# A change to a kernel

A Trainium2 kernel in raw Bass. Each change is traced through the code before it is run; then its result is given, and at the end why.

## The inputs

From the reference program:

~~~python
kernel_name = 'mk_gnn_resnorm_d1_gnn_r64_a62aba'
_drawn_inputs = setup_inputs
def setup_inputs(seed: int=0):
    np.random.seed(seed)
    _w = jnp.asarray
    def _rec_inputs():
        import jax
        import jax.numpy as jnp
        _gk = jax.random.key(seed)
        x = -0.0003713 + 1 * jax.random.normal(jax.random.fold_in(_gk, 1), (100000, 128), jnp.float32)
        src = jax.random.randint(jax.random.fold_in(_gk, 2), (50000,), 0, 100000, jnp.int32)
        dst = jnp.minimum((100000 * jax.random.uniform(jax.random.fold_in(_gk, 3), (50000,)) ** 2.0).astype(jnp.int32), 99999)
        _o = jnp.argsort(dst, stable=True)
        src = src[_o]
        dst = dst[_o]
        edge_attr_64 = 0.000155561 + 1.00019 * jax.random.normal(jax.random.fold_in(_gk, 11), (50000, 64), jnp.float32)
        return (x, src, dst, edge_attr_64)
    x, src, dst, edge_attr_64 = _rec_inputs()
    def _L0_gnn_setup():
        import jax, jax.numpy as jnp
        import numpy as np
        N, E, D, ED = (100000, 9375, 128, 64)
        RMS_EPS = 1.1920929e-07
        DEG_POWER = 0.5
        key = jax.random.key(seed)
        ks = jax.random.split(key, 12)
        s = 0.05
        return {'x': jax.random.normal(ks[0], (N, D), jnp.float32), 'edge_index': jax.random.randint(ks[1], (2, E), 0, N, jnp.int32), 'edge_attr': jax.random.normal(ks[2], (E, ED), jnp.float32), 'W1n': jax.random.normal(ks[3], (D, D), jnp.float32) * s, 'b1n': jnp.zeros((D,), jnp.float32), 'W2n': jax.random.normal(ks[4], (D, D), jnp.float32) * s, 'b2n': jnp.zeros((D,), jnp.float32), 'W1e': jax.random.normal(ks[5], (ED, D), jnp.float32) * s, 'b1e': jnp.zeros((D,), jnp.float32), 'W2e': jax.random.normal(ks[6], (D, D), jnp.float32) * s, 'b2e': jnp.zeros((D,), jnp.float32), 'gin_eps': jnp.float32(0.0), 'rms_w': jnp.ones((D,), jnp.float32)}
    _L0_gnn_all = _L0_gnn_setup()
    _L0_gnn_in = {k: v for k, v in _L0_gnn_all.items() if k in ('W1n', 'b1n', 'W2n', 'b2n', 'W1e', 'b1e', 'W2e', 'b2e', 'gin_eps', 'rms_w')}
    del _L0_gnn_all
    return {'x': x, 'src': src, 'dst': dst, 'edge_attr_64': edge_attr_64, 'L0_gnn_W1n': _L0_gnn_in['W1n'], 'L0_gnn_b1n': _L0_gnn_in['b1n'], 'L0_gnn_W2n': _L0_gnn_in['W2n'], 'L0_gnn_b2n': _L0_gnn_in['b2n'], 'L0_gnn_W1e': _L0_gnn_in['W1e'], 'L0_gnn_b1e': _L0_gnn_in['b1e'], 'L0_gnn_W2e': _L0_gnn_in['W2e'], 'L0_gnn_b2e': _L0_gnn_in['b2e'], 'L0_gnn_gin_eps': _L0_gnn_in['gin_eps'], 'L0_gnn_rms_w': _L0_gnn_in['rms_w']}
def setup_inputs(seed=0):
    import zlib
    import numpy as np
    out = dict(_drawn_inputs(seed))
    spreads = {'L0_gnn_b1n': (0.0, 0.413),
     'L0_gnn_b2n': (0.0, 0.1),
     'L0_gnn_b1e': (0.0, 2.0),
     'L0_gnn_b2e': (0.0, 2.0),
     'L0_gnn_rms_w': (1.0, 0.2)}
    factors = {'edge_attr_64': 6.833, 'L0_gnn_W1e': 6.826, 'L0_gnn_W2e': 5.415}
    for name, (base, spread) in spreads.items():
        noise = np.random.default_rng([zlib.crc32(name.encode()), seed]).standard_normal(out[name].shape)
        drawn = base * np.exp(spread * noise) if base else spread * noise
        out[name] = jnp.asarray(drawn.astype(out[name].dtype))
    for name, factor in factors.items():
        out[name] = (out[name] * factor).astype(out[name].dtype)
    return out
~~~

## The kernel

This version passes the check below. Parts that the changes do not touch are left out, as marked.

~~~python
import concourse.bass as bass
from concourse import mybir
from contextlib import ExitStack
class Count:
    def __init__(self, i, per, base):
        self.i, self.per, self.base = i, per, base
    def __add__(self, k):
        return Count(self.i, self.per, self.base + k)
    def __sub__(self, k):
        return Count(self.i, self.per, self.base - k)
    def __mul__(self, k):
        return Count(self.i, self.per * k, self.base * k)
# ... lines 13 to 17 left out
def build(nc, x, src, dst, edge_attr, W1n, b1n, W2n, b2n, W1e, b1e, W2e, b2e, gin_eps, rms_w, out):
    f32 = mybir.dt.float32
    bf16 = mybir.dt.bfloat16
    f16 = mybir.dt.float16
    i32 = mybir.dt.int32
    ALU = mybir.AluOpType
    ACT = mybir.ActivationFunctionType
    P = 128
    N, D = x.shape
    E, ED = edge_attr.shape
    RMS_EPS = 1.1920929e-07
    LN_EPS = 1e-05
    TB = 4
    W = TB * P
    TILES = -(-E // P)
    BATCHES = -(-TILES // TB)
    BATCHES += BATCHES % 2
    FULL = E // P
    REST = E - FULL * P
# ... lines 37 to 43 stand in the diff
    HIGH += HIGH % 2
    HCH = -(-HIGH // P)
    DIGIT = 2048
    assert E < 65504
    NPP = N // P
    NREM = N - NPP * P
    BN = 16
    SPB = BN // TB
    BLOCKS = -(-(NPP + 1) // BN)
    LASTC = NPP - (BLOCKS - 1) * BN
# ... lines 54 to 56 left out
    agg_d = nc.dram_tensor("agg_scratch", (N, D), f32)
    high_d = nc.dram_tensor("src_high_scratch", (CH * P * P,), f16)
    seg_d = nc.dram_tensor("segment_number_scratch", (CH * P * P,), bf16)
    agg_rows = agg_d[:, :]
    with ExitStack() as ctx:
        def sb(name, shape, dt=f32):
            return ctx.enter_context(nc.sbuf_tensor(name, shape, dt))
        def sem(name):
            return ctx.enter_context(nc.semaphore(name))
        def sems(name, n):
            return [sem(f"{name}{i}") for i in range(n)]
        ident = sb("ident", [P, P])
        iota_i = sb("iota_i", [P, HIGH], i32)
        iota_h = sb("iota_h", [P, HIGH], f16)
        gidx_i = sb("gidx_i", [P, CH, P], i32)
        gidx = sb("gidx", [P, CH, P])
        high_i = sb("high_i", [P, HCH], i32)
        high_no = sb("high_no", [P, HCH])
        ones = sb("ones", [P, P])
        ones_b = sb("ones_b", [P, P], bf16)
        xn = sb("xn", [P, XR, BN, D])
        on = sb("on", [P, 2, BN, D])
        w1e = sb("w1e", [ED, D])
        w2e = sb("w2e", [D, D])
        w1n = sb("w1n", [D, D])
        w2n = sb("w2n", [D, D])
        b1e_c = sb("b1e_c", [D, 1])
        b1n_c = sb("b1n_c", [D, 1])
        rms_b = sb("rms_b", [P, D])
        eps1 = sb("eps1", [P, 1])
# ... lines 87 to 98 stand in the diff
        seg_b = sb("seg_b", [P, CH, P], bf16)
        listing = early.enter_context(ExitStack())
        def sb(name, shape, dt=f32):
            return listing.enter_context(nc.sbuf_tensor(name, shape, dt))
        src_r = sb("src_r", [P, CH, P], i32)
        dst_r = sb("dst_r", [P, CH, P], i32)
        nxt_r = sb("nxt_r", [P, CH, P], i32)
        prv_r = sb("prv_r", [P, CH, P], i32)
        hi_r = sb("hi_r", [P, CH, P], i32)
        lo_r = sb("lo_r", [P, CH, P], i32)
        src_hi_r = sb("src_hi_r", [P, CH, P], i32)
        src_lo_r = sb("src_lo_r", [P, CH, P], i32)
        rows = [sb(f"rows{k}", [P, CH, P]) for k in range(COLS)]
        dst_f = sb("dst_f", [P, CH, P])
        nxt_f = sb("nxt_f", [P, CH, P])
        prv_f = sb("prv_f", [P, CH, P])
        new_f = sb("new_f", [P, CH, P])
        fst_f = sb("fst_f", [P, CH, P])
        open_row = sb("open_row", [1, CH * P + 1])
        open_in = sb("open_in", [1, CH * P])
        open_col = sb("open_col", [P, CH])
        listing.close()
# ... lines 121 to 126 stand in the diff
        sums_t = sb("sums_t", [P, HCH, P])
# ... lines 128 to 143 stand in the diff
        same = sb("same", [P, 2, TB, P])
        carry = sb("carry", [P, 2, TB, P])
        sums = sb("sums", [P, 2, D])
        scaled = sb("scaled", [P, 2, TB, D])
        early.close()
        def sb(name, shape, dt=f32):
            return persistent.enter_context(nc.sbuf_tensor(name, shape, dt))
        ag = sb("ag", [P, AR, BN, D])
        comb = sb("comb", [P, 2, TB, D])
        cT = sb("cT", [P, 2, W])
        hn = sb("hn", [P, 2, W])
        res = sb("res", [P, 2, TB, D])
        rw = sb("rw", [P, 4, TB, D])
        yn = sb("yn", [P, 2, TB, D])
        squares = sb("squares", [P, 4, TB - 1, D])
        last_squares = sb("last_squares", [P, 4, D])
# ... lines 160 to 164 left out
        dev = sb("dev", [P, 4, TB, D])
# ... lines 166 to 168 left out
        ps = [ctx.enter_context(nc.psum_tensor(f"bank{i}", [P, 512], f32)) for i in range(8)]
        zero_set = sem("zero_set")
        consts = sem("consts")
        ident_s = sem("ident_s")
        pads_set = sem("pads_set")
# ... lines 174 to 179 stand in the diff
        pchain = sem("pchain")
        lasts_ready = sem("lasts_ready")
# ... lines 182 to 194 stand in the diff
        cnt_ready = sem("cnt_ready")
        cnt_turned = sem("cnt_turned")
        digits_ready = sem("digits_ready")
        high_out = sem("high_out")
        ea_in = sems("ea_in", 2)
        segq_in = sems("segq_in", 2)
        xs_in = sems("xs_in", XS)
        highq_in = sems("highq_in", 2)
        picks_ready = sem("picks_ready")
        counts_picked = sem("counts_picked")
# ... lines 205 to 207 left out
        ds_ready = sem("ds_ready")
# ... lines 209 to 220 left out
        scaled_ready = sem("scaled_ready")
# ... lines 222 to 251 left out
        def at(n):
            return n.value() if isinstance(n, Count) else n
        def need(eng, s, value):
            if not (isinstance(value, int) and value <= 0):
                eng.wait_ge(s, at(value))
        def apart(eng, passed):
            eng.sem_inc(passed, 1)
# ... lines 259 to 273 left out
        ZERO_COLS = 2 * BN
        ZERO_DMAS = -(-NPP // ZERO_COLS) + 1
        ROW_DMAS = 14
        WEIGHTS = 8
        def index_rows(eng, tile, a, off):
            lo = 1 if off < 0 else 0
            n = 0
            if off < 0:
                eng.dma_start(tile[0:1, 0, 1:P], a[0:P - 1].rearrange("(o c) -> o c", o=1)).then_inc(rows_in, 16)
                eng.dma_start(tile[1:P, 0, :], a[P + off:P * P + off].rearrange("(p c) -> p c", c=P)).then_inc(rows_in, 16)
                n += 2
            span = P * P * (CH - 1)
            eng.dma_start(tile[:, lo:CH - 1, :],
                          a[lo * P * P + off:span + off].rearrange("(k p c) -> p k c", p=P, c=P)).then_inc(rows_in, 16)
            more = FULL - P * (CH - 1)
            eng.dma_start(tile[0:more, CH - 1, :],
                          a[span + off:FULL * P + off].rearrange("(p c) -> p c", c=P)).then_inc(rows_in, 16)
            eng.dma_start(tile[more:more + 1, CH - 1, 0:REST - off],
                          a[FULL * P + off:E].rearrange("(o c) -> o c", o=1)).then_inc(rows_in, 16)
            return n + 3
        x_main = x[0:NPP * P, :].rearrange("(p i) d -> p i d", p=P)
        ag_main = agg_d[0:NPP * P, :].rearrange("(p i) d -> p i d", p=P)
        out_main = out[0:NPP * P, :].rearrange("(p i) d -> p i d", p=P)
        @block.sync
        def _(sp):
            sp.wait_ge(pads_set, 4)
            for tile, a, off in ((dst_r, dst, 0), (nxt_r, dst, 1)):
                index_rows(sp, tile, a, off)
            for o, i in ((w1e[:, :], W1e), (w2e[:, :], W2e), (w1n[:, :], W1n), (w2n[:, :], W2n),
                         (b1e_c[:, :], b1e.rearrange("(p o) -> p o", o=1)),
                         (b1n_c[:, :], b1n.rearrange("(p o) -> p o", o=1)),
# ... lines 305 to 312 stand in the diff
            def high_load(b, s):
                need(sp, picks_ready, b - 1)
                apart(sp, sp_passed)
                sp.dma_start(highq[:, s, :],
                             high_d[bass.ds(at(b * W), W)].rearrange("(o c) -> o c", o=1).partition_broadcast(P)
                             ).then_inc(highq_in[s], 16)
            def edge_loads(b, u):
                s = u % 2
                need(sp, eaT_done, b - 1)
                apart(sp, sp_passed)
                if isinstance(b, int) and b * W + W > E:
                    whole = FULL - b * TB
                    sp.dma_start(ea[:, s, 0:whole, :],
                                 edge_attr[b * W:FULL * P, :].rearrange("(j p) d -> p j d", p=P)).then_inc(ea_in[s], 16)
                    sp.dma_start(ea[0:REST, s, whole, :], edge_attr[FULL * P:E, :]).then_inc(ea_in[s], 16)
                else:
                    sp.dma_start(ea[:, s, :, :],
                                 edge_attr[bass.ds(at(b * W), W), :].rearrange("(j p) d -> p j d", p=P)).then_inc(ea_in[s], 16)
                need(sp, masks_ready, b - 1)
                apart(sp, sp_passed)
                sp.dma_start(segq[:, s, :],
                             seg_d[bass.ds(at(b * W), W)].rearrange("(o c) -> o c", o=1).partition_broadcast(P)
# ... lines 335 to 339 left out
            run(sp, BATCHES, 2, edge_loads, peel=2)
            def load_block(tile, slot, whole, view, B, landed):
                if isinstance(B, int) and B == BLOCKS - 1:
                    sp.dma_start(tile[:, slot, 0:LASTC, :], view[:, B * BN:NPP, :]).then_inc(landed, 16)
                    sp.dma_start(tile[0:NREM, slot, LASTC, :], whole[NPP * P:N, :]).then_inc(landed, 16)
                else:
                    sp.dma_start(tile[:, slot, :, :], view[:, bass.ds(at(B * BN), BN), :]).then_inc(landed, 16)
            for B in range(XR):
                load_block(xn, B, x, x_main, B, xn_in[B])
            for s in range(2):
                sp.wait_ge(scattered[s], 16 * TB * (BATCHES // 2))
            def node_block(B, u):
                if live(B, BLOCKS):
                    need(sp, comb_ready, (B - AR + 1) * SPB)
                    load_block(ag, u % AR, agg_d, ag_main, B, ag_in[u % AR])
                    if not isinstance(B, int) or B >= XR:
                        sp.wait_ge(y_ready, at((B - XR + 1) * SPB))
                        load_block(xn, u % XR, x, x_main, B, xn_in[u % XR])
                C, o = B - XR, (u - XR) % 2
                if live(C, BLOCKS):
                    need(sp, fin_ready, (C + 1) * SPB)
                    if isinstance(C, int) and C == BLOCKS - 1:
                        sp.dma_start(out_main[:, C * BN:NPP, :], on[:, o, 0:LASTC, :]).then_inc(out_sent[o], 16)
                        sp.dma_start(out[NPP * P:N, :], on[0:NREM, o, LASTC, :]).then_inc(out_sent[o], 16)
                    else:
                        sp.dma_start(out_main[:, bass.ds(at(C * BN), BN), :], on[:, o, :, :]).then_inc(out_sent[o], 16)
            run(sp, BLOCKS, XR, node_block, tail=XR)
            for o in range(2):
                blocks = len(range(o, BLOCKS, 2))
                sp.wait_ge(out_sent[o], 16 * (blocks + int((BLOCKS - 1) % 2 == o)))
        @block.gpsimd
# ... lines 371 to 377 stand in the diff
                               pattern=[[-1, P]], channel_multiplier=1).then_inc(ident_s, 1)
            pool.iota(iota_i[:, :], pattern=[[1, HIGH]], base=0, channel_multiplier=0).then_inc(consts, 1)
            pool.iota(gidx_i[:, :, :], pattern=[[P * P, CH], [1, P]], base=0, channel_multiplier=P).then_inc(consts, 1)
            pool.iota(high_i[:, :], pattern=[[P, HCH]], base=0, channel_multiplier=1).then_inc(consts, 1)
            pool.memset(ones[:, :], 1.0).then_inc(consts, 1)
# ... lines 383 to 388 stand in the diff
                apart(pool, pool_passed)
                for j in range(TB):
                    pool.indirect_dma_start(out=xs[:, u, j, :], out_offset=None, in_=x,
                                            in_offset=bass.IndirectOffsetOnAxis(ap=gat_i[:, u, j:j + 1], axis=0)
                                            ).then_inc(xs_in[u], 16)
            def scatter(b, u):
                s = u % 2
                if isinstance(b, int) and b == 0:
                    pool.wait_ge(agg_zeroed, ZERO_DMAS * 16)
                pool.wait_ge(sidx_ready, at(b + 1))
                for j in range(TB):
                    pool.wait_ge(scaled_ready, at(b * TB + j + 1))
                    apart(pool, pool_passed)
                    pool.indirect_dma_start(out=agg_rows,
                                            out_offset=bass.IndirectOffsetOnAxis(ap=sca_i[:, u, j:j + 1], axis=0),
                                            in_=scaled[:, s, j, :], in_offset=None,
                                            bounds_check=N - 1, oob_is_err=False).then_inc(scattered[s], 16)
            def gather_scatter(b, u):
                scatter(b, u)
                if live(b + XS, BATCHES):
                    gather(b + XS, u)
            for b in range(XS):
                gather(b, b)
            run(pool, BATCHES, XS, gather_scatter, peel=1)
            def node_step(n, u):
                m, s = n - 5, (u - 5) % 4
                if live(m, STEPS):
                    pool.wait_ge(res_ready, at(m + 1))
                    need(pool, y_ready, m - 3)
                    pool.tensor_tensor(rw[:, s, :, :], res[:, s % 2, :, :],
                                       rms_b[:, :].unsqueeze(1).to_broadcast([P, TB, D]), ALU.mult).then_inc(rw_ready, 1)
                m, s = n - 8, (u - 8) % 4
                if live(m, STEPS):
                    pool.wait_ge(mean_ready, at(m + 1))
                    need(pool, fin_ready, m - 3)
                    pool.tensor_tensor(dev[:, s, :, :], yn[:, s % 2, :, :],
                                       neg_mean[:, s % 2, :].unsqueeze(2).to_broadcast([P, TB, D]),
                                       ALU.add).then_inc(dev_ready, 1)
                m, s = n - 11, (u - 11) % 4
                if live(m, STEPS):
# ... lines 429 to 433 left out
                    pool.tensor_tensor(on[:, o, h:h + TB, :], dev[:, s, :, :],
                                       vrt[:, s % 2, :].unsqueeze(2).to_broadcast([P, TB, D]),
                                       ALU.mult).then_inc(fin_ready, 1)
            run(pool, STEPS, SPB * XR, node_step, tail=11)
        @block.scalar
        def _(act):
            for k, b2 in ((0, b2e), (1, b2n)):
                act.dma_start(bias_f[:, k, :], b2.rearrange("(o d) -> o d", o=1).partition_broadcast(P)
                              ).then_inc(bias_in, 16)
            act.wait_ge(pads_set, 4)
# ... lines 444 to 461 stand in the diff
                s = u % 2
                need(act, counted, b - 1)
                for j in range(TB):
                    act.activation(steps[:, s, j, :], iota_h[:, 0:P], ACT.Sign,
                                   bias=cols[STEP][:, bass.ds(at(b * TB + j), 1)]).then_inc(steps_ready, 1)
            run(act, BATCHES, 2, count_step)
            def tile_out(b, u, j):
                s = u % 2
                t = b * TB + j
# ... lines 471 to 479 stand in the diff
                    act.wait_ge(eaT_done, at(b + 1))
                    need(act, h_done, b - 1)
                    act.activation(eaT[:, s, :], ps[2][0:ED, :], ACT.Copy).then_inc(eaT_ready, 1)
                if live(b - 1, BATCHES):
                    tile_out(b - 1, u - 1, 0)
                if live(b, BATCHES):
                    act.wait_ge(deg_ready, at(b + 1))
                    need(act, masks_ready, b - 1)
                    act.activation(ds[:, s, :], deg[:, s, :], ACT.Sqrt).then_inc(ds_ready, 1)
                    act.wait_ge(h_done, at(b + 1))
                    need(act, m_done, b - 1)
                    act.activation(he[:, s, :], ps[3][:, :], ACT.Relu, bias=b1e_c[:, 0:1]).then_inc(h_ready, 1)
                if live(b - 1, BATCHES):
                    for j in range(1, TB):
                        tile_out(b - 1, u - 1, j)
            run(act, BATCHES, 2, edge_step, tail=1, peel=1)
            def node_step(n, u):
                m, s = n - 7, (u - 7) % 2
                if live(m, STEPS):
                    act.wait_ge(rin_ready, at(m + 1))
                    need(act, y_ready, m - 1)
                    act.activation(rrt[:, s, :], rin[:, s, :], ACT.Sqrt).then_inc(rrt_ready, 1)
                m, s = n - 2, (u - 2) % 2
                if live(m, STEPS):
                    act.wait_ge(cT_done, at(m + 1))
                    need(act, hn_done, m - 1)
                    act.activation(cT[:, s, :], ps[s][:, :], ACT.Copy).then_inc(cT_ready, 1)
                m, s = n - 3, (u - 3) % 2
                if live(m, STEPS):
                    act.wait_ge(hn_done, at(m + 1))
                    need(act, o_done, m - 1)
                    act.activation(hn[:, s, :], ps[2 + s][:, :], ACT.Relu, bias=b1n_c[:, 0:1]).then_inc(hn_ready, 1)
                m, s = n - 11, (u - 11) % 2
                if live(m, STEPS):
                    act.wait_ge(vin_ready, at(m + 1))
                    need(act, fin_ready, m - 1)
                    act.activation(vrt[:, s, :], vin[:, s, :], ACT.Sqrt).then_inc(vrt_ready, 1)
# ... lines 517 to 532 left out
            run(act, STEPS, SPB * XR, node_step, tail=11)
        @block.vector
        def _(dve):
            done = [0]
            def link(ins):
# ... lines 538 to 574 stand in the diff
            link(dve.scalar_tensor_tensor(fst_f[:, :, :], gidx[:, :, :], 1.0, new_f[:, :, :], ALU.add, ALU.mult))
            for k in range(CH):
                dve.tensor_tensor_scan(rows[SEG][:, k, :], ones[:, :], new_f[:, k, :], 0.0, ALU.mult, ALU.add)
                last = dve.tensor_tensor_scan(prv_f[:, k, :], ones[:, :], fst_f[:, k, :], 0.0, ALU.mult, ALU.max)
            link(last)
            last = dve.tensor_copy(seg_b[:, :, :], rows[SEG][:, :, :])
            dve.tensor_copy(open_col[:, :], prv_f[:, :, P - 1]).then_inc(lasts_ready, 1)
# ... lines 582 to 603 stand in the diff
                s = u % 2
                need(dve, counted, b - 1)
                for j in range(TB):
                    dve.tensor_scalar(oh_hi[:, s, j, :], iota_h[:, :], cols[HI][:, bass.ds(at(b * TB + j), 1)], None,
                                      ALU.is_equal).then_inc(high_hot, 1)
            run(dve, BATCHES, 2, count_step)
# ... lines 610 to 615 stand in the diff
            link(dve.tensor_copy(sums_flat[:, 512:HCH * P], ps[5][:, 0:HCH * P - 512]))
            dve.tensor_tensor(cnt2[:, :, 0], sums_t[:, :, 0], sums_t[:, :, P - 1], ALU.add)
            link(dve.tensor_tensor(cnt2[:, :, 1:P], sums_t[:, :, 1:P], sums_t[:, :, 0:P - 1], ALU.subtract))
            link(dve.tensor_scalar(cnt_i[:, :], cnt2[:, :, :].rearrange("p c l -> p (c l)"), 0.5, None, ALU.mult))
# ... lines 620 to 634 stand in the diff
                                                    ps[s][:, j * P:(j + 1) * P], ALU.is_equal, ALU.mult,
                                                    accum_out=deg[:, s, j:j + 1])
                last.then_inc(deg_picked, 1)
                dve.wait_ge(deg_picked, at(b + 1))
                dve.tensor_scalar(deg[:, s, :], deg[:, s, :], 1.0, None, ALU.max).then_inc(deg_floored, 1)
                dve.wait_ge(deg_floored, at(b + 1))
                dve.reciprocal(deg[:, s, :], deg[:, s, :]).then_inc(deg_ready, 1)
            def edge_step(b, u):
                s = u % 2
                need(dve, scattered[s], (b // 2 - XS // 2 + 1) * 16 * TB)
                dve.tensor_copy(sca_i[:, u, :], cols[SCAT][:, bass.ds(at(b * TB), TB)]).then_inc(sidx_ready, 1)
                dve.wait_ge(segq_in[s], at((b // 2 + 1) * 16))
                need(dve, tile_summed, (b - 1) * TB)
                dve.tensor_scalar(carry[:, s, :, :].rearrange("p j c -> p (j c)"), segq[:, s, :], 0.0,
                                  ident[:, P - 1:P], ALU.is_equal, ALU.mult)
                dve.wait_ge(ds_ready, at(b + 1))
                for j in range(TB):
                    last = dve.tensor_scalar(same[:, s, j, :], segq[:, s, j * P:(j + 1) * P],
                                             cols[SEG][:, bass.ds(at(b * TB + j), 1)], ds[:, s, j:j + 1],
                                             ALU.is_equal, ALU.mult)
                last.then_inc(masks_ready, 1)
                if live(b + 2, BATCHES):
                    pick_columns(b + 2, s)
                dve.wait_ge(xs_in[u], at((b // XS + 1) * 16 * TB))
                dve.wait_ge(m_done, at(b + 1))
                dve.tensor_tensor(msg[:, s, :, :].rearrange("p j d -> p (j d)"), ps[4 + s][:, :],
                                  xs[:, u, :, :].rearrange("p j d -> p (j d)"), ALU.add).then_inc(msg_ready, 1)
                if live(b + XS, BATCHES):
                    dve.tensor_copy(gat_i[:, u, :], cols[SRC][:, bass.ds(at((b + XS) * TB), TB)]
# ... lines 664 to 673 stand in the diff
                    dve.wait_ge(res_ready, at(m + 1))
                    need(dve, rin_sum, m - 1)
                    dve.scalar_tensor_tensor(last_squares[:, s, :], res[:, s, TB - 1, :], 1.0, res[:, s, TB - 1, :],
                                             ALU.mult, ALU.mult, accum_out=ssq[:, s, TB - 1:TB]).then_inc(ssq_last, 1)
                m, s, r = n - 10, (u - 10) % 2, (u - 10) % 4
                if live(m, STEPS):
                    dve.wait_ge(dev_ready, at(m + 1))
                    need(dve, vin_sum, m - 1)
                    dve.scalar_tensor_tensor(last_squares[:, 2 + s, :], dev[:, r, TB - 1, :], 1.0, dev[:, r, TB - 1, :],
                                             ALU.mult, ALU.mult, accum_out=var_sum[:, s, TB - 1:TB]
                                             ).then_inc(var_last, 1)
                m, s = n - 7, (u - 7) % 4
                if live(m, STEPS):
# ... lines 687 to 690 left out
                    for j in range(TB):
                        last = dve.scalar_tensor_tensor(yn[:, s % 2, j, :], rw[:, s, j, :], rrt[:, s % 2, j:j + 1],
                                                        xn[:, xsl, h + j, :], ALU.mult, ALU.add,
# ... lines 694 to 696 left out
                if live(m, STEPS):
# ... lines 698 to 700 left out
                    dve.tensor_scalar(rin[:, s, :], ssq[:, s, :], 1.0 / D, RMS_EPS, ALU.mult, ALU.add
                                      ).then_inc(rin_sum, 1)
                m, s = n - 10, (u - 10) % 2
                if live(m, STEPS):
# ... lines 705 to 707 left out
                    dve.tensor_scalar(vin[:, s, :], var_sum[:, s, :], 1.0 / D, LN_EPS, ALU.mult, ALU.add
                                      ).then_inc(vin_sum, 1)
                s = u % 2
                if live(n, STEPS):
# ... lines 712 to 715 left out
                    dve.scalar_tensor_tensor(comb[:, s, :, :], xn[:, xsl, h:h + TB, :], eps1[:, 0:1],
                                             ag[:, asl, h:h + TB, :], ALU.mult, ALU.add).then_inc(comb_ready, 1)
                m, s = n - 6, (u - 6) % 2
                if live(m, STEPS):
                    dve.wait_ge(rin_sum, at(m + 1))
                    dve.reciprocal(rin[:, s, :], rin[:, s, :]).then_inc(rin_ready, 1)
                m, s = n - 10, (u - 10) % 2
                if live(m, STEPS):
                    dve.wait_ge(vin_sum, at(m + 1))
                    dve.reciprocal(vin[:, s, :], vin[:, s, :]).then_inc(vin_ready, 1)
                m, s = n - 7, (u - 7) % 2
                if live(m, STEPS):
                    dve.wait_ge(y_ready, at(m + 1))
                    need(dve, dev_ready, m - 1)
                    dve.tensor_scalar(neg_mean[:, s, :], ysum[:, s, :], -1.0 / D, None,
                                      ALU.mult).then_inc(mean_ready, 1)
                m, s = n - 4, (u - 4) % 2
                if live(m, STEPS):
# ... lines 734 to 737 left out
                    need(dve, rw_ready, m - 1)
                    dve.tensor_tensor(res[:, s, :, :].rearrange("p j d -> p (j d)"), ps[4 + s][:, :],
                                      xn[:, xsl, h:h + TB, :].rearrange("p j d -> p (j d)"),
                                      ALU.add).then_inc(res_ready, 1)
# ... lines 742 to 764 stand in the diff
                    pe.wait_ge(high_hot, at(b * TB + j + 1))
                    pe.wait_ge(steps_ready, at(b * TB + j + 1))
                    first = isinstance(b, int) and b == 0 and j == 0
                    end = isinstance(b, int) and b == BATCHES - 1 and j == TB - 1
                    pe.matmul(ps[0][:, :], steps[:, s, j, :], oh_hi[:, s, j, 0:512], start=first, stop=end)
                    last = pe.matmul(ps[1][:, 0:HIGH - 512], steps[:, s, j, :], oh_hi[:, s, j, 512:HIGH],
# ... lines 771 to 773 left out
            pe.wait_ge(cnt_ready, 1)
            pe.wait_ge(cols_ready, COLS)
            for c in range(HCH):
                last = pe.transpose(ps[4 + c // 4][:, (c % 4) * P:(c % 4 + 1) * P], cnt[:, c * P:(c + 1) * P],
# ... lines 778 to 783 stand in the diff
                    pe.wait_ge(picks_ready, at(b + 1))
                    need(pe, deg_picked, b - 1)
                for c in range(HCH):
                    for d in range(2):
                        last = pe.matmul(ps[s][:, j * P:(j + 1) * P], picks[:, s, c, j * P:(j + 1) * P],
                                         digits[:, d, c * P:(c + 1) * P], start=c + d == 0,
                                         stop=c == HCH - 1 and d == 1)
                if j == TB - 1:
                    last.then_inc(counts_picked, 1)
            def tile_sum(b, u, j):
# ... lines 794 to 798 left out
                need(pe, scaled_ready, t - 1)
                first = isinstance(t, int) and t == 0
                last = pe.matmul(ps[6 + j % 2][:, 0:D], same[:, s, j, :], msg[:, s, j, :], start=True, stop=first)
                if not first:
                    pe.wait_ge(sums_ready, at(t))
                    last = pe.matmul(ps[6 + j % 2][:, 0:D], carry[:, s, j, :], sums[:, (j - 1) % 2, :],
                                     start=False, stop=True)
                last.then_inc(tile_summed, 1)
            def edge_step(b, u):
                s = u % 2
                if live(b, BATCHES):
                    loads = (b // 2 + 1) * 16 + (16 if isinstance(b, int) and b * W + W > E else 0)
# ... lines 811 to 813 left out
                    for j in range(TB):
                        last = pe.transpose(ps[2][0:ED, j * P:(j + 1) * P], ea[:, s, j, :], ident[:, :])
# ... lines 816 to 820 left out
                if live(b, BATCHES):
                    pe.wait_ge(eaT_ready, at(b + 1))
                    need(pe, h_ready, b)
                    pe.matmul(ps[3][:, :], w1e[:, :], eaT[:, s, :], start=True, stop=True).then_inc(h_done, 1)
# ... lines 825 to 828 left out
                if live(b, BATCHES):
                    need(pe, msg_ready, b - 1)
                    pe.matmul(ps[4 + s][:, :], ones_b[:, :], bias[:, 0, :, :].rearrange("p j d -> p (j d)"),
# ... lines 832 to 848 left out
            def node_step(n, u):
# ... lines 850 to 867 left out
                if live(m, STEPS):
                    pe.wait_ge(cT_ready, at(m + 1))
                    need(pe, hn_ready, m - 1)
                    pe.matmul(ps[2 + s][:, :], w1n[:, :], cT[:, s, :], start=True, stop=True).then_inc(hn_done, 1)
# ... lines 872 to 890 left out
~~~

## The check

Each version is built for the chip and then run in the instruction-level simulator with its race detector on. The run must end, and the outputs must be finite and agree with the reference within bounds. A version can fail by a data race, a semaphore race, a deadlock, NaN or inf, wrong values, a read of memory that it has not written, or a refusal by the build. The simulator fills memory that was never written with NaN and refuses most reads of bytes that still belong to an earlier tile. The race detector takes semaphore waits and drains, with what follows from them, as order. Queue order serves between TensorE's matmuls and transposes, except in the row-tile case below; on another engine it does not order a compute instruction's write after an earlier compute instruction's read, whatever the distance. It also counts as data races, when nothing orders them, two engines on one PSUM bank and 32-partition quadrant, reads included; two matmuls from different row tiles of one tiling mode into one bank and quadrant; and two Pool instructions in which different Q7 cores both read or both write the same 16 partitions, the cores being counted from each operand's start partition. A wait on an engine's compute instruction covers its earlier compute instructions. Most reads of SBUF or PSUM bytes last written under another tensor's name are refused, padding included.

## Change 1, to the kernel above

~~~diff
--- before.py
+++ after.py
@@ -37,7 +37,7 @@
     CH = TB
     assert BATCHES * TB <= CH * P and FULL // P == CH - 1
     NO_NODE = 2 * N
-    XS = 18
+    XS = 24
     assert XS % 2 == 0
     SKIP = 1000000.0
     HIGH = -(-N // P)
@@ -87,12 +87,13 @@
         bias_f = sb("bias_f", [P, 2, D])
         bias_r = sb("bias_r", [P, 2, D])
         bias_s = sb("bias_s", [P, 2, D])
+        bias_m = sb("bias_m", [P, 2, D])
         bias_p = sb("bias_p", [P, 2, D], bf16)
         bias = sb("bias", [P, 2, TB, D], bf16)
         persistent, early = ctx, ctx.enter_context(ExitStack())
         def sb(name, shape, dt=f32):
             return early.enter_context(nc.sbuf_tensor(name, shape, dt))
-        HI, STEP, SRC, SCAT, SEG, RDEG, SRC_LO = range(7)
+        HI, STEP, SRC, SRC_LO, SCAT, SEG, LEN = range(7)
         COLS = 7
         cols = [sb(f"cols{k}", [P, CH * P]) for k in range(COLS)]
         high_b = sb("high_b", [P, CH, P], f16)
@@ -121,6 +122,18 @@
         def sb(name, shape, dt=f32):
             return early.enter_context(nc.sbuf_tensor(name, shape, dt))
         xs = sb("xs", [P, XS, TB, D])
+        digits = sb("digits", [P, 2, HCH * P], f16)
+        gat_i = sb("gat_i", [P, XS, TB], i32)
+        sca_i = sb("sca_i", [P, XS, TB], i32)
+        ea = sb("ea", [P, 2, TB, ED])
+        segq = sb("segq", [P, 2, W], bf16)
+        highq = sb("highq", [P, 2, W], f16)
+        picks = sb("picks", [P, 2, HCH, W], f16)
+        deg = sb("deg", [P, 2, 2 * TB])
+        ds = sb("ds", [P, 2, 2 * TB])
+        counting = early.enter_context(ExitStack())
+        def sb(name, shape, dt=f32):
+            return counting.enter_context(nc.sbuf_tensor(name, shape, dt))
         oh_hi = sb("oh_hi", [P, 2, TB, HIGH], f16)
         steps = sb("steps", [P, 2, TB, P], f16)
         cnt = sb("cnt", [P, HCH * P])
@@ -128,16 +141,10 @@
         cnt2 = sb("cnt2", [P, HCH, P])
         cnt_i = sb("cnt_i", [P, HCH * P], i32)
         digit_i = sb("digit_i", [P, 2, HCH * P], i32)
-        digits = sb("digits", [P, 2, HCH * P], f16)
-        gat_i = sb("gat_i", [P, XS, TB], i32)
-        sca_i = sb("sca_i", [P, XS, TB], i32)
-        ea = sb("ea", [P, 2, TB, ED])
-        segq = sb("segq", [P, 2, W], bf16)
-        highq = sb("highq", [P, 2, W], f16)
-        picks = sb("picks", [P, 2, HCH, W], f16)
+        counting.close()
+        def sb(name, shape, dt=f32):
+            return early.enter_context(nc.sbuf_tensor(name, shape, dt))
         picked = sb("picked", [P, 2, TB, P])
-        deg = sb("deg", [P, 2, TB])
-        ds = sb("ds", [P, 2, TB])
         eaT = sb("eaT", [ED, 2, W])
         he = sb("he", [P, 2, W])
         msg = sb("msg", [P, 2, TB, D])
@@ -174,6 +181,7 @@
         rows_in = sem("rows_in")
         wts_in = sem("wts_in")
         bias_in = sem("bias_in")
+        bias_ready = sem("bias_ready")
         agg_zeroed = sem("agg_zeroed")
         dchain = sem("dchain")
         achain = sem("achain")
@@ -182,13 +190,18 @@
         lasts_turned = sem("lasts_turned")
         open_scanned = sem("open_scanned")
         open_turned = sem("open_turned")
-        len_ready = sem("len_ready")
-        rdeg_ready = sem("rdeg_ready")
+        lists_ready = sem("lists_ready")
+        dst_parts_ready = sem("dst_parts_ready")
+        src_parts_ready = sem("src_parts_ready")
+        src_ready = sem("src_ready")
+        high_ready = sem("high_ready")
         rows_ready = sem("rows_ready")
         cols_turned = sem("cols_turned")
         cols_ready = sem("cols_ready")
         seg_out = sem("seg_out")
         iota_set = sem("iota_set")
+        eps_ready = sem("eps_ready")
+        gidx_set = sem("gidx_set")
         high_hot = sem("high_hot")
         steps_ready = sem("steps_ready")
         counted = sem("counted")
@@ -305,8 +318,17 @@
                          (rms_b[:, :], rms_w.rearrange("(o d) -> o d", o=1).partition_broadcast(P)),
                          (eps1[:, :], gin_eps.rearrange("(o d) -> o d", o=1).partition_broadcast(P))):
                 sp.dma_start(o, i).then_inc(wts_in, 16)
+            sp.wait_ge(rows_in, 16 * ROW_DMAS)
+            sp.wait_ge(wts_in, 16 * WEIGHTS)
+            sp.wait_ge(zero_set, 1)
+            for c in range(0, NPP, ZERO_COLS):
+                w = min(ZERO_COLS, NPP - c)
+                sp.dma_start(ag_main[:, c:c + w, :],
+                              on.rearrange("p o i d -> p (o i) d")[:, 0:w, :]).then_inc(agg_zeroed, 16)
+            sp.dma_start(agg_d[NPP * P:N, :], on[0:NREM, 0, 0, :]).then_inc(agg_zeroed, 16)
             sp.wait_ge(rows_ready, 1)
             sp.dma_start(seg_d[:].rearrange("(k p c) -> p k c", p=P, c=P), seg_b[:, :, :]).then_inc(seg_out, 16)
+            sp.wait_ge(high_ready, 1)
             sp.dma_start(high_d[:].rearrange("(k p c) -> p k c", p=P, c=P), high_b[:, :, :]).then_inc(high_out, 16)
             sp.wait_ge(seg_out, 16)
             sp.wait_ge(high_out, 16)
@@ -371,7 +393,6 @@
         def _(pool):
             for t, v in ((dst_r, NO_NODE), (nxt_r, NO_NODE), (prv_r, NO_NODE), (src_r, 0)):
                 pool.memset(t[:, :, :], v).then_inc(pads_set, 1)
-            pool.memset(on[:, :, :, :], 0.0).then_inc(zero_set, 1)
             pool.memset(ident[:, :], 0.0).then_inc(pchain, 1)
             pool.wait_ge(pchain, 1)
             pool.affine_select(out=ident[:, :], in_=ident[:, :], compare_op=ALU.not_equal, fill=1.0, base=0,
@@ -383,6 +404,25 @@
             pool.memset(ones_b[:, :], 1.0).then_inc(consts, 1)
             pool.memset(cnt[:, :], 0.0).then_inc(consts, 1)
             pool.memset(ea[:, :, :, :], 0.0).then_inc(consts, 1)
+            pool.memset(on[:, :, :, :], 0.0).then_inc(zero_set, 1)
+            links = [1]
+            def link(ins):
+                links[0] += 1
+                ins.then_inc(pchain, 1)
+                pool.wait_ge(pchain, links[0])
+            pool.wait_ge(bias_in, 32)
+            pool.wait_ge(ident_s, 1)
+            link(pool.memset(bias_s[:, :, :], 0.0))
+            for k in range(3):
+                link(pool.tensor_copy(bias_p[:, :, :], bias_f[:, :, :]))
+                link(pool.tensor_copy(bias_r[:, :, :], bias_p[:, :, :]))
+                pool.tensor_tensor(bias_f[:, :, :], bias_f[:, :, :], bias_r[:, :, :], ALU.subtract)
+                link(pool.tensor_tensor(bias_m[:, :, :], bias_r[:, :, :],
+                                        ident[:, k:k + 1].unsqueeze(1).to_broadcast([P, 2, D]), ALU.mult))
+                link(pool.tensor_tensor(bias_s[:, :, :], bias_s[:, :, :], bias_m[:, :, :], ALU.add))
+            for j in range(TB):
+                last = pool.tensor_copy(bias[:, :, j, :], bias_s[:, :, :])
+            last.then_inc(bias_ready, 1)
             def gather(b, u):
                 pool.wait_ge(gidx_ready, at(b + 1))
                 need(pool, msg_ready, b - XS + 1)
@@ -407,6 +447,7 @@
                 scatter(b, u)
                 if live(b + XS, BATCHES):
                     gather(b + XS, u)
+            pool.wait_ge(cols_turned, COLS)
             for b in range(XS):
                 gather(b, b)
             run(pool, BATCHES, XS, gather_scatter, peel=1)
@@ -444,18 +485,19 @@
             for tile, a, off in ((prv_r, dst, -1), (src_r, src, 0)):
                 index_rows(act, tile, a, off)
             act.wait_ge(rows_in, 16 * ROW_DMAS)
-            act.wait_ge(wts_in, 16 * WEIGHTS)
-            act.wait_ge(zero_set, 1)
-            for c in range(0, NPP, ZERO_COLS):
-                w = min(ZERO_COLS, NPP - c)
-                act.dma_start(ag_main[:, c:c + w, :],
-                              on.rearrange("p o i d -> p (o i) d")[:, 0:w, :]).then_inc(agg_zeroed, 16)
-            act.dma_start(agg_d[NPP * P:N, :], on[0:NREM, 0, 0, :]).then_inc(agg_zeroed, 16)
-            act.wait_ge(len_ready, 1)
-            act.activation(rows[RDEG][:, :, :], rows[RDEG][:, :, :], ACT.Sqrt).then_inc(rdeg_ready, 1)
-            for k in range(COLS):
+            for f, r in ((dst_f, dst_r), (prv_f, prv_r), (nxt_f, nxt_r)):
+                act.activation(f[:, :, :], r[:, :, :], ACT.Copy).then_inc(lists_ready, 1)
+            act.activation(rows[SRC][:, :, :], src_r[:, :, :], ACT.Copy).then_inc(src_ready, 1)
+            def column(k):
                 act.wait_ge(cols_turned, k + 1)
                 act.activation(cols[k][:, :], ps[4 + k % 2][:, :], ACT.Copy).then_inc(cols_ready, 1)
+            column(HI)
+            column(STEP)
+            act.wait_ge(src_parts_ready, 1)
+            act.activation(rows[SRC_LO][:, :, :], src_lo_r[:, :, :], ACT.Copy).then_inc(src_ready, 1)
+            act.activation(high_b[:, :, :], src_hi_r[:, :, :], ACT.Copy).then_inc(high_ready, 1)
+            for k in range(SRC, COLS):
+                column(k)
             act.wait_ge(cols_ready, COLS)
             act.wait_ge(iota_set, 1)
             def count_step(b, u):
@@ -471,9 +513,10 @@
                 act.wait_ge(tile_summed, at(t + 1))
                 act.activation(sums[:, j % 2, :], ps[6 + j % 2][:, 0:D], ACT.Copy).then_inc(sums_ready, 1)
                 if j == 0:
+                    act.wait_ge(ds_ready, at(b + 1))
                     need(act, scattered[s], b // 2 * 16 * TB)
                 act.activation(scaled[:, s, j, :], ps[6 + j % 2][:, 0:D], ACT.Copy,
-                               scale=cols[RDEG][:, bass.ds(at(t), 1)]).then_inc(scaled_ready, 1)
+                               scale=ds[:, s, TB + j:TB + j + 1]).then_inc(scaled_ready, 1)
             def edge_step(b, u):
                 s = u % 2
                 if live(b, BATCHES):
@@ -485,6 +528,7 @@
                 if live(b, BATCHES):
                     act.wait_ge(deg_ready, at(b + 1))
                     need(act, masks_ready, b - 1)
+                    need(act, scaled_ready, (b - 1) * TB)
                     act.activation(ds[:, s, :], deg[:, s, :], ACT.Sqrt).then_inc(ds_ready, 1)
                     act.wait_ge(h_done, at(b + 1))
                     need(act, m_done, b - 1)
@@ -538,37 +582,19 @@
                 done[0] += 1
                 ins.then_inc(dchain, 1)
                 dve.wait_ge(dchain, done[0])
-            dve.wait_ge(bias_in, 32)
-            dve.wait_ge(ident_s, 1)
-            for k in range(3):
-                link(dve.tensor_copy(bias_p[:, :, :], bias_f[:, :, :]))
-                link(dve.tensor_copy(bias_r[:, :, :], bias_p[:, :, :]))
-                if k == 0:
-                    link(dve.tensor_scalar(bias_s[:, :, :], bias_r[:, :, :], ident[:, k:k + 1], None, ALU.mult))
-                else:
-                    link(dve.scalar_tensor_tensor(bias_s[:, :, :], bias_r[:, :, :], ident[:, k:k + 1],
-                                                  bias_s[:, :, :], ALU.mult, ALU.add))
-                link(dve.tensor_tensor(bias_f[:, :, :], bias_f[:, :, :], bias_r[:, :, :], ALU.subtract))
-            for j in range(TB):
-                last = dve.tensor_copy(bias[:, :, j, :], bias_s[:, :, :])
-            link(last)
             dve.wait_ge(consts, 7)
             dve.tensor_copy(iota_h[:, :], iota_i[:, :]).then_inc(iota_set, 1)
             dve.tensor_copy(high_no[:, :], high_i[:, :])
-            link(dve.tensor_copy(gidx[:, :, :], gidx_i[:, :, :]))
+            dve.tensor_copy(gidx[:, :, :], gidx_i[:, :, :]).then_inc(gidx_set, 1)
+            dve.wait_ge(gidx_set, 1)
             dve.wait_ge(rows_in, 16 * ROW_DMAS)
-            dve.tensor_copy(dst_f[:, :, :], dst_r[:, :, :])
-            dve.tensor_copy(nxt_f[:, :, :], nxt_r[:, :, :])
             dve.tensor_scalar(hi_r[:, :, :], dst_r[:, :, :], 7, None, ALU.arith_shift_right)
-            dve.tensor_scalar(lo_r[:, :, :], dst_r[:, :, :], P - 1, None, ALU.bitwise_and)
+            link(dve.tensor_scalar(lo_r[:, :, :], dst_r[:, :, :], P - 1, None, ALU.bitwise_and))
+            dve.tensor_copy(rows[HI][:, :, :], hi_r[:, :, :])
+            dve.tensor_scalar(rows[STEP][:, :, :], lo_r[:, :, :], -1.0, 0.5, ALU.mult, ALU.add).then_inc(dst_parts_ready, 1)
             dve.tensor_scalar(src_hi_r[:, :, :], src_r[:, :, :], 7, None, ALU.arith_shift_right)
-            dve.tensor_scalar(src_lo_r[:, :, :], src_r[:, :, :], P - 1, None, ALU.bitwise_and)
-            dve.tensor_copy(rows[SRC][:, :, :], src_r[:, :, :])
-            link(dve.tensor_copy(prv_f[:, :, :], prv_r[:, :, :]))
-            dve.tensor_copy(rows[HI][:, :, :], hi_r[:, :, :])
-            dve.tensor_scalar(rows[STEP][:, :, :], lo_r[:, :, :], -1.0, 0.5, ALU.mult, ALU.add)
-            dve.tensor_copy(rows[SRC_LO][:, :, :], src_lo_r[:, :, :])
-            dve.tensor_copy(high_b[:, :, :], src_hi_r[:, :, :])
+            dve.tensor_scalar(src_lo_r[:, :, :], src_r[:, :, :], P - 1, None, ALU.bitwise_and).then_inc(src_parts_ready, 1)
+            dve.wait_ge(lists_ready, 3)
             dve.tensor_tensor(nxt_f[:, :, :], dst_f[:, :, :], nxt_f[:, :, :], ALU.is_equal)
             link(dve.tensor_tensor(new_f[:, :, :], dst_f[:, :, :], prv_f[:, :, :], ALU.not_equal))
             dve.scalar_tensor_tensor(rows[SCAT][:, :, :], nxt_f[:, :, :], SKIP, dst_f[:, :, :], ALU.mult, ALU.add)
@@ -582,22 +608,20 @@
             link(last)
             dve.memset(open_row[:, 0:1], 0.0)
             dve.wait_ge(lasts_turned, 1)
-            link(dve.tensor_copy(open_in[:, :], ps[4][0:1, :]))
+            link(dve.tensor_copy(open_in[:, :], ps[6][0:1, :]))
             link(dve.tensor_tensor_scan(open_row[:, 1:CH * P + 1], open_in[:, :], open_in[:, :], 0.0,
                                         ALU.max, ALU.max))
             dve.sem_inc(open_scanned, 1)
             dve.wait_ge(open_turned, 1)
-            link(dve.tensor_copy(open_col[:, :], ps[5][:, 0:CH]))
+            link(dve.tensor_copy(open_col[:, :], ps[7][:, 0:CH]))
             for k in range(CH):
                 last = dve.tensor_scalar(fst_f[:, k, :], prv_f[:, k, :], open_col[:, k:k + 1], None, ALU.max)
             link(last)
             link(dve.scalar_tensor_tensor(new_f[:, :, :], fst_f[:, :, :], -1.0, gidx[:, :, :], ALU.mult, ALU.add))
-            link(dve.tensor_scalar(new_f[:, :, :], new_f[:, :, :], 2.0, None, ALU.add))
-            dve.reciprocal(rows[RDEG][:, :, :], new_f[:, :, :]).then_inc(len_ready, 1)
-            dve.sem_inc(rows_ready, 1)
+            dve.tensor_scalar(rows[LEN][:, :, :], new_f[:, :, :], 2.0, None, ALU.add).then_inc(rows_ready, 1)
             dve.wait_ge(wts_in, 16 * WEIGHTS)
-            link(dve.tensor_scalar(eps1[:, :], eps1[:, :], 1.0, None, ALU.add))
-            dve.wait_ge(cols_ready, COLS)
+            dve.tensor_scalar(eps1[:, :], eps1[:, :], 1.0, None, ALU.add).then_inc(eps_ready, 1)
+            dve.wait_ge(cols_ready, SRC + 1)
             dve.tensor_copy(gat_i[:, :, :].rearrange("p b j -> p (b j)"), cols[SRC][:, 0:XS * TB]
                             ).then_inc(gidx_ready, XS)
             def count_step(b, u):
@@ -610,6 +634,14 @@
             dve.wait_ge(counted, BATCHES)
             dve.tensor_copy(cnt[:, 0:512], ps[0][:, :])
             dve.tensor_copy(cnt[:, 512:HIGH], ps[1][:, 0:HIGH - 512]).then_inc(cnt_ready, 1)
+            def pick_columns(b, s):
+                dve.wait_ge(highq_in[s], at((b // 2 + 1) * 16))
+                need(dve, counts_picked, b - 1)
+                for c in range(HCH):
+                    last = dve.tensor_scalar(picks[:, s, c, :], highq[:, s, :], high_no[:, c:c + 1], None, ALU.is_equal)
+                last.then_inc(picks_ready, 1)
+            for b in range(2):
+                pick_columns(b, b)
             dve.wait_ge(cnt_turned, 1)
             sums_flat = sums_t[:, :, :].rearrange("p c l -> p (c l)")
             dve.tensor_copy(sums_flat[:, 0:512], ps[4][:, :])
@@ -620,15 +652,10 @@
             dve.tensor_scalar(digit_i[:, 0, :], cnt_i[:, :], DIGIT - 1, None, ALU.bitwise_and)
             link(dve.tensor_scalar(digit_i[:, 1, :], cnt_i[:, :], 65536 - DIGIT, None, ALU.bitwise_and))
             dve.tensor_copy(digits[:, :, :], digit_i[:, :, :]).then_inc(digits_ready, 1)
-            def pick_columns(b, s):
-                dve.wait_ge(highq_in[s], at((b // 2 + 1) * 16))
-                need(dve, counts_picked, b - 1)
-                for c in range(HCH):
-                    last = dve.tensor_scalar(picks[:, s, c, :], highq[:, s, :], high_no[:, c:c + 1], None, ALU.is_equal)
-                last.then_inc(picks_ready, 1)
             def degrees(b, s):
                 dve.wait_ge(counts_picked, at(b + 1))
                 need(dve, ds_ready, b - 1)
+                dve.tensor_copy(deg[:, s, TB:2 * TB], cols[LEN][:, bass.ds(at(b * TB), TB)])
                 for j in range(TB):
                     last = dve.scalar_tensor_tensor(picked[:, s, j, :], iota_h[:, 0:P],
                                                     cols[SRC_LO][:, bass.ds(at(b * TB + j), 1)],
@@ -664,10 +691,10 @@
                                     ).then_inc(gidx_ready, 1)
                 if live(b + 1, BATCHES):
                     degrees(b + 1, 1 - s)
-            for b in range(2):
-                pick_columns(b, b)
+            dve.wait_ge(cols_ready, COLS)
             degrees(0, 0)
             run(dve, BATCHES, XS, edge_step, peel=1)
+            dve.wait_ge(eps_ready, 1)
             def node_step(n, u):
                 m, s = n - 6, (u - 6) % 2
                 if live(m, STEPS):
@@ -742,23 +769,30 @@
             run(dve, STEPS, SPB * XR, node_step, tail=10)
         @block.tensor
         def _(pe):
-            pe.wait_ge(ident_s, 1)
-            pe.wait_ge(consts, 7)
-            pe.wait_ge(lasts_ready, 1)
-            for k in range(CH):
-                last = pe.transpose(ps[4][0:1, k * P:(k + 1) * P], open_col[:, k:k + 1], ident[:, :])
-            last.then_inc(lasts_turned, 1)
-            pe.wait_ge(open_scanned, 1)
-            for k in range(CH):
-                last = pe.transpose(ps[5][:, k:k + 1], open_row[0:1, k * P:(k + 1) * P], ident[0:1, 0:1])
-            last.then_inc(open_turned, 1)
-            pe.wait_ge(rows_ready, 1)
-            pe.wait_ge(rdeg_ready, 1)
-            for k in range(COLS):
+            def turn(k):
                 need(pe, cols_ready, k - 1)
                 for c in range(CH):
                     last = pe.transpose(ps[4 + k % 2][:, c * P:(c + 1) * P], rows[k][:, c, :], ident[:, :])
                 last.then_inc(cols_turned, 1)
+            pe.wait_ge(ident_s, 1)
+            pe.wait_ge(consts, 7)
+            pe.wait_ge(dst_parts_ready, 1)
+            turn(HI)
+            turn(STEP)
+            pe.wait_ge(lasts_ready, 1)
+            for k in range(CH):
+                last = pe.transpose(ps[6][0:1, k * P:(k + 1) * P], open_col[:, k:k + 1], ident[:, :])
+            last.then_inc(lasts_turned, 1)
+            pe.wait_ge(src_ready, 2)
+            turn(SRC)
+            turn(SRC_LO)
+            pe.wait_ge(open_scanned, 1)
+            for k in range(CH):
+                last = pe.transpose(ps[7][:, k:k + 1], open_row[0:1, k * P:(k + 1) * P], ident[0:1, 0:1])
+            last.then_inc(open_turned, 1)
+            pe.wait_ge(rows_ready, 1)
+            for k in range(SCAT, COLS):
+                turn(k)
             def count_step(b, u):
                 s = u % 2
                 for j in range(TB):
@@ -778,6 +812,7 @@
                                     ident[:, :])
             last.then_inc(cnt_turned, 1)
             pe.wait_ge(wts_in, 16 * WEIGHTS)
+            pe.wait_ge(bias_ready, 1)
             pe.wait_ge(digits_ready, 1)
             def pick_counts(b, s, j):
                 if j == 0:
~~~

### Trace

1. The hunks, in the diff's order.
 - `XS` goes 18 to 24. This touches `xs`, `gat_i`, `sca_i`, `xs_in`, and the unroll of the Pool and Vector batch loops.
 - `bias_m` is added; the column numbers are permuted, and `LEN` replaces `RDEG`.
 - `digits`, `gat_i`, `sca_i`, `ea`, `segq`, `highq`, `picks`, `deg` and `ds` move ahead of a new `counting` scope; `deg` and `ds` widen to 8. `picked`, `eaT`, `he`, `msg` and the rest now lie over the counting tiles.
 - Eight semaphores come, two go.
 - Sync takes the zeroing DMAs and waits on `high_ready`.
 - Pool makes the bias pieces and waits on `cols_turned` before gathering.
 - Scalar converts the index lists; `scaled` takes its scale from `ds`.
 - Vector loses the bias and conversion work, moves `pick_columns` up and copies `LEN` into `deg`.
 - TensorE turns columns in stages, with banks 6 and 7 for the open-segment turns.

2. Space. BATCHES is 98, HIGH 782, HCH 7. The old early tiles after `listing` sum to 127328 bytes. The new ones are `xs` 49152 + `digits` 3584 + indices 768 + `ea`/`segq`/`highq` 6144 + `picks` 14336 + `deg`/`ds` 128 = 74112, plus the larger of counting (36064) and the edge tiles (29696, taking `msg`, `same`, `carry` as fp32). The peak is 110176, which shrinks. `bias_m` adds 1024 persistent bytes. Semaphores grow by 12 in all.

3. Do tiles written early touch the listing? Listing is 20 tiles of 2048 (8 raw, 7 rows, 5 floats), then 2052 + 2048 + 16, about 45076 bytes. `xs` now spans 0 to 49152, so it alone covers the listing. `ea` and `cnt`, memset at the start, lie above, and so does `gat_i`, which Vector writes while rows are still being turned.

4. Can a gather overwrite a listing tile still in use? Pool waits `cols_turned` 7 and `gidx_ready`. The seven turns read all rows. Vector's last listing access is the `rows[LEN]` write, which increments `rows_ready`, and TensorE waits on it before turn 4. Scalar's late reader is `high_b` from `src_hi_r`. It precedes `column(SRC)`, whose `cols_ready` 3 is what `need(pe, cols_ready, k - 1)` demands at k = 4. Hence `cols_turned` 7 follows every listing reader.

5. The counting overlay, relative to the base: `picked` 74112–78208, `eaT` –82304, `he` –86400, `msg` –90496, `same` –94592, `carry` –98688, `sums` –99712, `scaled` –103808. Underneath: `oh_hi` –86624, `steps` –88672, `cnt` –92256, `sums_t` –95840, `cnt2` –99424, `cnt_i` –103008, `digit_i` –110176.
 - `picked` over `oh_hi`: Vector waited `counted` 98.
 - `eaT` and `he` (Scalar) follow `eaT_done` and `h_done`, TensorE increments later than the count matmuls.
 - `msg` over `steps` and `cnt`: `m_done` is later than the `cnt` transposes.
 - `same` and `carry` over `sums_t` and `cnt2` are Vector writes after Vector reads, which queue order does not order. The `link` on the subtract, and the one on `cnt_i`, wait for those reads.
 - `sums` and `scaled` over `cnt_i` and `digit_i`: the digit copy increments `digits_ready`, TensorE waits on it, and Scalar waits on `tile_summed`. No open pair remains.

6. Node tiles over the changed layout. Sync waits for both full `scattered` counts before loading `ag`; Vector's `comb` follows `ag_in` and the rest follows from it. All early work feeds the scatters, so this is ordered.

7. Pool bias chain. `links` starts at 1, matching the `ident` memset. `bias_p` from `bias_f` is linked, then `bias_r` is linked. The subtract into `bias_f` is not linked itself, but the next linked multiply comes later on the same engine, and a wait on it covers the subtract. Does the next trip's `bias_p` copy see the new `bias_f`? It does. All operands start at partition 0 and sit in SBUF, so each Q7 core keeps its own partitions. Column k of `ident` keeps piece k in row k, each representable in bf16. `bias_ready` gates TensorE before the bias matmuls.

8. Scalar conversions. `Copy` from int32 computes in FP32; values reach 200000, below 2^24, so they are exact. `lists_ready` 3 guards Vector's reads and in-place writes. `high_b` holds at most 781, exact in fp16, and Sync waits on `high_ready`. The Scalar `wts_in` wait is gone, but `b1e_c` is read after `h_done`, and TensorE waited `wts_in`.

9. Could the staged turns deadlock? TensorE turns 0 and 1 after `dst_parts_ready`, which Vector issues before needing `lists_ready`. Scalar issues the lists first, then columns 0 and 1, then waits `src_parts_ready`, already issued by Vector. `lasts_ready` needs only Vector. `src_ready` reaches 2. Turn 2 needs `cols_ready` 1, turn 3 needs 2. `open_scanned`, `open_turned` and `rows_ready` alternate, then turns 4 to 6 need 3 to 5. There is no cycle.

10. Banks. During the open turns Vector reads 6 and 7 while Scalar reads 4 and 5 and TensorE writes 4 or 5 under `need`. Vector's read of bank 7 precedes `rows_ready`; the later tile sums in 6 and 7 come after it. Vector and Scalar share no bank there.

11. Vector links removed. `gidx_set` covers `iota_h`, `high_no` and `gidx`. `hi_r` and `lo_r` are covered by the link on `lo_r`. `eps1` is closed by `eps_ready` before the node steps. `gat_i` waits `cols_ready` 3, and `cols[SRC]` is index 2. The other columns are read after `cols_ready` 7.

12. `deg` and `ds`. For b = 0 the `LEN` copy fills 4:8 and the picks fill 0:4. `deg_picked` 1 covers both before the floor; the reciprocal and `Sqrt` then take all 8. Is `deg[:, s]` free at b = 2? `ds_ready` 1 says batch 0 was read. `ds` at b = 2 needs `masks_ready` 1 and `scaled_ready` 4, both for batch 0; Scalar issued those four tiles in `edge_step(1)`. At b = 97, slot 1 needs 96 and 384, already issued. Lengths are at least 1, so the floor changes nothing, and sqrt(1/len) is the old scale.

13. `pick_columns` for 0 and 1 now stands before `cnt_turned`. It waits `highq_in`, and `high_load` needs no picks for b below 2. The call site is left out. TensorE needs no pick before turning `cnt`. `picks` lies outside `counting`.

14. XS = 24. At slot reuse, b = 24 needs `scattered[0]` (12 − 12 + 1)·64 = 64, batch 0. `gidx_ready` starts at 24, and the copy for b + 24 brings b + 25. `xs_in[u]` wants 64 then 128. Batches 96 and 97 use slots 0 and 1, keeping parity. The bodies of `run` and `live` are left out; 98 is four blocks of 24 and 2, and nothing printed ties them to 18.

15. Zeroing. 25 + 1 DMAs make 416, which Pool awaits before scatter 0. `zero_set` comes from Pool ahead of its waits.

16. No fault was found. The riskiest new access is the gather into `xs` over the listing, closed by `pool.wait_ge(cols_turned, COLS)` together with the `cols_ready` need at turn 4. The counting overlay comes second, closed by the links and `digits_ready`. What remains uncertain lies in the lines left out. The forecast is a pass.

Verdict before the run: it passes the check (chance of passing: 84 in 100).

### Result

The version passed the check.

## Why change 1 passed

A near version failed with a data race:

~~~text
RaceCondition: Single-core race (core 0)
WRITE(xs) without proper synchronization with prior op READ(rows4) which is PE instruction #25, but this WRITE is only synchronized with PE instructions through #24. The current op is SDMA packets on SWDGE queue 0 (qPoolDynamic) engines 0,1,2,3,4,5,6,7,8,9,10,11,12,13,14,15 (#48 on engine 0).
Prior Instruction I-9990 :  PE Matmult wait:S[cols_ready]>=3 out=[dt.float32@bank4_set:[[512, 128], [1, 128]]] in=[dt.float32@ident_set:[[128, 128], [1, 128]], dt.float32@rows4_set:[[512, 128], [1, 128]]] start_tensor_calc=True stop_tensor_calc=True is_transpose=True tile_size=(128, 128) tile_position=(0, 0) 
[cut]
~~~

From that version to this one:

~~~diff
--- before.py
+++ after.py
@@ -448,4 +448,5 @@
                 if live(b + XS, BATCHES):
                     gather(b + XS, u)
+            pool.wait_ge(cols_turned, COLS)
             for b in range(XS):
                 gather(b, b)
@@ -528,4 +529,5 @@
                     act.wait_ge(deg_ready, at(b + 1))
                     need(act, masks_ready, b - 1)
+                    need(act, scaled_ready, (b - 1) * TB)
                     act.activation(ds[:, s, :], deg[:, s, :], ACT.Sqrt).then_inc(ds_ready, 1)
                     act.wait_ge(h_done, at(b + 1))
~~~

The easiest break is `xs`. `listing.close()` frees the index tiles and `xs` takes the same bytes. The old kernel filled `gat_i` only after `dve.wait_ge(cols_ready, COLS)`, so every row had been turned by then. The change lowers that wait to `SRC + 1`, which is 3, so `gidx_ready` can rise while `rows[SCAT]`, `rows[SEG]` and `rows[LEN]` are still to be turned.

`pool.wait_ge(cols_turned, COLS)` restores the order. The seventh turn finishes after all the others. It also implies `rows_ready`, hence Vector's last listing write, and `cols_ready` 3, hence Scalar's read of `src_hi_r`.

The near version lacks that line, and its message names the pair: a gather's WRITE of `xs` against the TensorE READ of `rows4`, the turn of SCAT with `wait:S[cols_ready]>=3`. Pool's knowledge of TensorE ended one instruction earlier.

The rule comes from the check's text: between a DMA and a compute instruction, only waits and drains, with what follows from them, are order here. The Trainium skill's DMA page likewise says that any semaphore wait happens on the issuing sequencer before dispatch, so the wait stands in the right place. The simulator's pass does not settle the chip; that is not run.

The trace in hindsight. The forecast was right. Step 4 decided it, with step 3 supplying the overlap: the near version's message names the very pair that step 4 closes.

Step 11, "The other columns are read after `cols_ready` 7", is false. Vector's `count_step` reads `cols[HI]` after `cols_ready` 3 only; HI is index 0, so it is still ready.

Step 9, "`lasts_ready` needs only Vector", is false. Vector reaches that increment only after `dve.wait_ge(lists_ready, 3)`, which Scalar raises; Scalar does so before it waits for any turned column, so there is still no cycle.

Step 15, "`zero_set` comes from Pool ahead of its waits", is false. `pool.wait_ge(pchain, 1)` stands before it; `zero_set` precedes the `bias_in` wait and later ones.

The byte totals, semaphore counts and slot values recount correctly. Steps 13 and 14 rested on left-out lines (the `high_load` call, `run`, `live`); the pass settles those doubts for the simulator.

To carry over. When a change lowers a wait so that work starts earlier, check whether the old count also protected bytes that the early work overwrites, and find the wait on the issuing engine that now covers the last reader of every overlaid tile.
